# A change to a kernel

A Trainium2 kernel in raw Bass. Each change is traced through the code before it is run; then its result is given, and at the end why.

## The inputs

From the reference program:

~~~python
kernel_name = 'mk_decoder_postln_d2_seqx_r4_5a7e97'
~~~

The reference program's inputs, by name, type and shape:

~~~text
x: float32 [8, 256, 256]
ctx_1024: float32 [8, 256, 256]
L0_attn_in_proj: float32 [256, 64]
L0_attn_out_proj: float32 [64, 256]
L0_attn_frequencies: float32 [64]
L0_attn_decays: float32 [64]
L0_attn_ss_W: float32 [256, 256]
L0_attn_ss_b: float32 [256]
L0_attn_gate_W: float32 [256, 256]
L0_attn_gate_b: float32 [256]
L0_attn_fin_W: float32 [256, 256]
L0_attn_fin_b: float32 [256]
L0_xattn_Wq: float32 [256, 256]
L0_xattn_Wk: float32 [256, 256]
L0_xattn_Wv: float32 [256, 256]
L0_xattn_Wo: float32 [256, 256]
L0_ffn_w_up: float32 [8, 1024, 256]
L0_ffn_w_down: float32 [8, 256, 1024]
L0_ffn_b_up: float32 [8, 1024]
L0_ffn_b_down: float32 [8, 256]
L0_ffn_w_router: float32 [8, 256]
L1_attn_w_qkv: float32 [256, 768]
L1_xattn_Wq: float32 [256, 256]
L1_xattn_bq: float32 [256]
L1_xattn_Wk: float32 [256, 256]
L1_xattn_bk: float32 [256]
L1_xattn_Wv: float32 [256, 256]
L1_xattn_bv: float32 [256]
L1_xattn_Wo: float32 [256, 256]
L1_xattn_bo: float32 [256]
L1_ffn_rw1: float32 [256, 256]
L1_ffn_rb1: float32 [256]
L1_ffn_rw2: float32 [256, 8]
L1_ffn_rb2: float32 [8]
L1_ffn_we1: float32 [8, 256, 1024]
L1_ffn_be1: float32 [8, 1024]
L1_ffn_we2: float32 [8, 1024, 256]
L1_ffn_be2: float32 [8, 256]
~~~

## The kernel

This version passes the check below. Parts that the changes do not touch are left out, as marked.

~~~python
from contextlib import ExitStack
import numpy as np
import concourse.bass as bass
from concourse import mybir
F32 = mybir.dt.float32
BF16 = mybir.dt.bfloat16
I32 = mybir.dt.int32
U32 = mybir.dt.uint32
ALU = mybir.AluOpType
ACT = mybir.ActivationFunctionType
AX = mybir.AxisListType
P = 128
B, S, D = 8, 256, 256
N = B * S
NT = N // P
QT = S // P
KC = D // P
NH, DK = 16, 16
HP = NH // 2
# ... lines 20 to 22 left out
E, U, TOPK = 8, 1024, 2
UC = U // P
# ... lines 25 to 28 left out
STEP = 16
class Core:
    def __init__(self, nc, stack):
        self.nc = nc
        self.stack = stack
# ... lines 34 to 39 left out
    def sb(self, name, shape, dtype=F32):
        return self.stack.enter_context(self.nc.sbuf_tensor(name, shape, dtype))
    def ps(self, name, shape=(P, 512), dtype=F32):
        return self.stack.enter_context(self.nc.psum_tensor(name, list(shape), dtype))
    def sem(self, name):
        self.sems.append(self.nc.alloc_semaphore(name))
        return self.sems[-1]
def fold(ap, n):
    return ap.rearrange("p (n c) -> p n c", n=n)
def spread(ap, n, axis):
    shape = list(ap.shape)
    shape.insert(axis, n)
    return ap.unsqueeze(axis).broadcast_to(shape)
def batch_of(x_all, i):
    step = QT * D // STEP
    return x_all[:, bass.ds(i * step, QT * D)]
# ... lines 56 to 58 left out
def wait_reuse(engine, sem, value):
    if not (isinstance(value, int) and value <= 0):
        engine.wait_ge(sem, value)
def each_batch(engine, body, last=(B - 1) * STEP):
    body(0)
    with engine.Fori(STEP, last + 1, STEP) as i:
        body(i)
class Norm:
# ... lines 67 to 72 left out
        self.summed = core.sem(f"{tag}_summed")
# ... lines 74 to 77 left out
        self.done = core.sem(f"{tag}_done")
        self.carrier = core.sem(f"{tag}_norm_carrier")
    def vector_moments(self, nc, dve, i):
        dve.wait_ge(self.summed, i + STEP)
        for qt in range(QT):
# ... lines 83 to 86 left out
        for qt in range(QT):
            last = nc.vector.bn_aggr(self.moments[:, qt, :], self.stats[:, qt, :])
        last.then_inc(self.moments_ready, STEP)
    def pool_rstd(self, nc, pool, i, minus_half):
        pool.wait_ge(self.moments_ready, i + STEP)
        nc.gpsimd.tensor_scalar(self.var[:, :], self.moments[:, :, 1], EPS, None, ALU.add)\
            .then_inc(self.var_ready, STEP)
        pool.wait_ge(self.var_ready, i + STEP)
        nc.gpsimd.tensor_tensor(self.rstd[:, :], self.var[:, :], minus_half[:, 0:QT], ALU.pow)\
            .then_inc(self.rstd_ready, STEP)
    def vector_scale(self, nc, dve, i, x_all, batch=None):
        dve.wait_ge(self.rstd_ready, i + STEP)
        for qt in range(QT):
            last = nc.vector.tensor_scalar(tile_of(x_all, i if batch is None else batch, qt),
                                           self.y[:, qt, :], self.moments[:, qt, 0:1],
                                           self.rstd[:, qt:qt + 1],
                                           ALU.subtract, ALU.mult)
        last.then_inc(self.done, STEP)
def kernel_spectrum(nc, a, g, mx):
    with ExitStack() as stack:
        core = Core(nc, stack)
# ... lines 108 to 122 left out
        const = core.sb("const", [P, 4 * P + 3 + NH // KC])
# ... lines 124 to 126 left out
        loaded = core.sem("p0_loaded")
# ... lines 128 to 133 left out
        with nc.Block() as block:
            @block.sync
            def _(sp):
                sp.dma_start(mode[:, 0:1], a["decays"]).then_inc(loaded, 16)
                sp.dma_start(mode[:, 1:2], a["frequencies"]).then_inc(loaded, 16)
                sp.dma_start(lag[:, :], a["lag"]).then_inc(loaded, 16)
                sp.dma_start(w_in[:, :], a["in_projT"]).then_inc(loaded, 16)
                sp.dma_start(w_out[:, :], a["out_proj"]).then_inc(loaded, 16)
                mx.load_transforms(sp, a)
                mx.load_weights(sp, a)
# ... lines 144 to 162 left out
            def _(dve):
# ... lines 164 to 191 left out
                nc.vector.tensor_tensor(modes[:, :], wave[:, :], decay_env[:, :], ALU.mult).then_inc(v, 1)
                dve.wait_ge(spec_done, 1)
                half = KC * D
                nc.vector.tensor_copy(mx.spec_re[:, :], re_ps[:, 0:half])
                nc.vector.tensor_copy(mx.spec_re2[:, :], re_ps[:, 0:half])
                nc.vector.tensor_copy(mx.spec_im[:, :], im_ps[:, 0:half]).then_inc(v, 1)
# ... lines 198 to 215 left out
            def _(pool):
                nc.gpsimd.memset(g.minus_half[:, :], -0.5)
                nc.gpsimd.memset(g.minus_one[:, :], -1.0)
                nc.gpsimd.memset(g.ones16[:, :], 1.0)
                nc.gpsimd.memset(g.ones_row[:, :], 1.0)
                pool.wait_ge(g.const_loaded, 16)
                nc.gpsimd.tensor_copy(g.ident[:, :], const[:, 0:P])
                nc.gpsimd.tensor_copy(g.ident16[:, :], const[:, 0:P])
                nc.gpsimd.tensor_copy(g.before16[:, :], const[:, P:2 * P])
                for h in range(2):
                    nc.gpsimd.tensor_copy(g.causal16[:, h, :], const[:, 2 * P:3 * P])
                nc.gpsimd.tensor_copy(g.pair_mask[:, :], const[:, 3 * P:3 * P + 2])
# ... lines 228 to 233 stand in the diff
        xb = core.sb("m_xb", [P, QT, D])
        xT = core.sb("m_xT", [P, KC, S])
        prod = core.sb("m_prod", [P, 4, KC * D])
        yf = core.sb("m_yf", [P, NF, D])
        yT = core.sb("m_yT", [P, KC, S])
        ssT = core.sb("m_ssT", [P, KC, S])
        gateT = core.sb("m_gateT", [P, KC, S])
        mixT = core.sb("m_mixT", [P, KC, S])
        xr = core.sb("m_xr", [P, QT, D])
        norm = Norm(core, "m")
        ps_xT, ps_re, ps_im, ps_gate, ps_y, ps_ss, ps_out = (core.ps(f"m_ps{n}") for n in range(7))
        xb_ready, xT_ps, xT_ready, u_ps, prod_ready, yf_ready = (
            core.sem(f"m_{n}") for n in ("xb_ready", "xT_ps", "xT_ready", "u_ps", "prod_ready", "yf_ready"))
        gate_ps, gate_ready, y_ps, yT_ready, ss_ps, ss_ready, mix_ready, out_ps, xr_ready = (
            core.sem(f"m_{n}") for n in ("gate_ps", "gate_ready", "y_ps", "yT_ready", "ss_ps", "ss_ready",
                                         "mix_ready", "out_ps", "xr_ready"))
        last_base = (B - 1) * STEP
        with nc.Block() as block:
            @block.sync
            def _(sp):
                load_later(sp)
            @block.gpsimd
            def _(pool):
# ... lines 257 to 263 left out
                def back(i):
                    wait_reuse(pool, norm.summed, i)
                    nc.gpsimd.tensor_tensor(xr[:, :, :], fold(batch_of(g.x_all, i), QT),
                                            spread(mx.fin_b[:, :], QT, 1), ALU.add).then_inc(xr_ready, STEP)
                pool.wait_ge(g.x_loaded, 16)
                pool.wait_ge(mx.loaded, mx.loads)
# ... lines 270 to 278 left out
            def _(pe):
                def front(j):
                    pe.wait_ge(xb_ready, j + STEP)
# ... lines 282 to 303 left out
                def inverse(i):
# ... lines 305 to 320 left out
                def project(i):
# ... lines 322 to 342 left out
            def _(act):
                def take(j):
                    act.wait_ge(xT_ps, j + STEP)
                    wait_reuse(act, gate_ps, j)
                    nc.scalar.activation(xT[:, :, :], fold(ps_xT[:, :], KC), ACT.Copy).then_inc(xT_ready, STEP)
# ... lines 348 to 376 left out
            def _(dve):
                def take(j):
                    wait_reuse(dve, u_ps, j)
                    nc.vector.tensor_copy(xb[:, :, :].rearrange("p t c -> p (t c)"), batch_of(g.x_all, j))\
                        .then_inc(xb_ready, STEP)
# ... lines 382 to 395 left out
                def back(i, following=None):
                    dve.wait_ge(out_ps, i + STEP)
                    dve.wait_ge(xr_ready, i + STEP)
                    wait_reuse(dve, norm.done, i)
                    nc.vector.tensor_tensor(norm.y[:, :, :], fold(ps_out[:, :], QT), xr[:, :, :], ALU.add)\
                        .then_inc(norm.summed, STEP)
# ... lines 402 to 406 left out
                dve.wait_ge(mx.loaded, mx.loads)
                take(0)
                spectrum(0)
                take(STEP)
                def batch(i):
                    spectrum(i + STEP)
                    mix(i)
                    back(i, i + 2 * STEP)
                each_batch(dve, batch, last_base - 2 * STEP)
                spectrum(last_base)
                mix(last_base - STEP)
# ... lines 418 to 423 stand in the diff
    HALF = UNITS // KC
    PAIRS = HP // KC
    GROUP = 1 if top else PAIRS
    PROBS = 2 if top else 4
    TURNED = 2 * GROUP
    LAG = 1 if top else 2
    AHEAD = 2 if top else 3
    def unit(u):
        u %= UNITS
        return u // HALF, u // PAIRS % QT, u % PAIRS
    def keys(qt):
        return qt + 1 if causal else QT
    with ExitStack() as stack:
        core = Core(nc, stack)
        xb = core.sb(f"{tag}_xb", [P, QT, D])
        xT = core.sb(f"{tag}_xT", [P, KC, S])
        cT = core.sb(f"{tag}_cT", [P, KC, S]) if cross else xT
        qT = core.sb(f"{tag}_qT", [P, KC, S])
        kz = core.sb(f"{tag}_kz", [P, KC, 2 if top else NH // KC, S])
        val = core.sb(f"{tag}_val", [P, QT, HP * 4 * DK])
# ... lines 444 to 449 left out
        inverse = core.sb(f"{tag}_inverse", [P, PROBS, 2])
        neg_max = core.sb(f"{tag}_neg_max", [P, 4, 2])
        ctxT = core.sb(f"{tag}_ctxT", [P, KC, S])
# ... lines 453 to 460 left out
        carrier = core.sem(f"{tag}_carrier")
        bq_ready = core.sem(f"{tag}_bq_ready")
        norm = Norm(core, tag)
# ... lines 464 to 466 left out
        j_bank = [core.ps(f"{tag}_j{n}") for n in range(2)]
        (xb_ready, cT_loaded, xT_ps, xT_ready, q_ready, qk_ps, k_ready, v_ps, v_ready, s_ps, s_read, max_ready,
         topk_ready, top_step, neg_ready, kept_ready, dropped_ready, subtracted, inverse_ready, p_ready, tp_ps,
         pt_ready, av_ps, ctx_ready, o_ps, residual_ready, val_zeroed, bk_ready) = (
            core.sem(f"{tag}_{n}") for n in (
# ... lines 472 to 475 left out
        last_base = (B - 1) * STEP
        def probT(u):
            if top:
                return turned_weights[:, u % TURNED, :, :, :]
            _, qt, j = unit(u)
# ... lines 481 to 483 left out
        def o_bank(m):
            return o_banks[m][:, 0:S] if len(o_banks) == KC else o_banks[0][:, m * S:(m + 1) * S]
        def batches(engine, body):
            body(0, 0, True, False)
            assert (B - 2) % AHEAD == 0
            with engine.Fori(STEP, last_base - AHEAD * STEP + 1, AHEAD * STEP) as i:
                for n in range(AHEAD):
                    body(i + n * STEP if n else i, (n + 1) % AHEAD, False, False)
            body(last_base, (B - 1) % AHEAD, False, True)
        with nc.Block() as block:
            @block.sync
            def _(sp):
                def load(j):
                    wait_reuse(sp, v_ps, j)
                    b_rows = KC * P // STEP
                    src = a["ctxT"][bass.ds(j * b_rows, KC * P), :]
                    sp.dma_start(cT[:, :, :], src.rearrange("(k p) s -> p k s", p=P)).then_inc(cT_loaded, 16)
# ... lines 501 to 506 left out
            def _(pool):
                def take(j):
                    wait_reuse(pool, xT_ps, j)
                    nc.gpsimd.tensor_copy(xb[:, :, :].rearrange("p t c -> p (t c)"), batch_of(g.x_all, j))\
                        .then_inc(xb_ready, STEP)
                def residual(i):
# ... lines 513 to 538 left out
                def body(i, n, first, last):
# ... lines 540 to 550 left out
            def _(pe):
                def turn_x(j):
                    pe.wait_ge(xb_ready, j + STEP)
                    wait_reuse(pe, v_ready, j)
                    for k in range(KC):
                        for t in range(QT):
                            last = nc.tensor.transpose(j_bank[1][:, k * S + t * P:k * S + (t + 1) * P],
                                                       xb[:, t, k * P:(k + 1) * P], g.ident[:, :])
                    last.then_inc(xT_ps, STEP)
# ... lines 560 to 575 left out
                def project_v(j, m, t):
# ... lines 577 to 588 left out
                def score(i, n, u):
                    m, qt, j = unit(u)
# ... lines 591 to 595 left out
                    seen = keys(qt) * P
                    out = fold(s_bank(n, u)[:, :], 2)[:, :, 0:seen]
                    if top:
                        rows = slice(32 * j, 32 * j + 32)
                        moving = kz[rows, m, :, 0:seen]
                    else:
                        rows = slice(0, P)
# ... lines 603 to 700 left out
                def take_x(j):
                    act.wait_ge(xT_ps, j + STEP)
                    wait_reuse(act, v_ps, j)
                    nc.scalar.activation(xT[:, :, :], fold(j_bank[1][:, :], KC), ACT.Copy)\
                        .then_inc(xT_ready, STEP)
# ... lines 706 to 775 left out
                def context(i, m):
                    act.wait_ge(av_ps, i + (m + 1) * HALF)
                    if m == 0:
                        wait_reuse(act, o_ps, i)
                    nc.scalar.activation(ctxT[:, m, :], o_bank(m), ACT.Copy).then_inc(ctx_ready, HALF)
# ... lines 781 to 822 left out
                def maxima(i, n, u):
                    seen = keys(unit(u)[1]) * P
                    dve.wait_ge(s_ps, i + u + 1)
                    nc.vector.tensor_reduce(neg_max[:, u % 4, :], fold(s_bank(n, u)[:, :], 2)[:, :, 0:seen],
                                            AX.X, ALU.max, negate=True).then_inc(max_ready, 1)
# ... lines 828 to 859 left out
                def add(i):
                    dve.wait_ge(o_ps, i + STEP)
                    dve.wait_ge(residual_ready, i + STEP)
                    nc.vector.tensor_tensor(norm.y[:, :, :], fold(j_bank[0][:, :], QT), norm.y[:, :, :], ALU.add)\
                        .then_inc(norm.summed, STEP)
# ... lines 865 to 899 left out
        core = Core(nc, stack)
        xb = core.sb(f"{tag}_xb", [P, 2, QT, D])
        xT = core.sb(f"{tag}_xT", [P, 2, KC, S])
# ... lines 903 to 905 left out
        xb_ready, xT_ps, xT_ready, hid_ps, hid_ready, logit_ps, logit_ready, x_stored = (
            core.sem(f"{tag}_{n}") for n in ("xb_ready", "xT_ps", "xT_ready", "hid_ps", "hid_ready", "logit_ps",
                                             "logit_ready", "x_stored"))
        with nc.Block() as block:
            @block.sync
            def _(sp):
                w.load(sp)
                sp.dma_start(x_rows.rearrange("(t p) c -> p t c", p=P), fold(g.x_all[:, :], NT))\
                    .then_inc(x_stored, 16)
                sp.dma_start(r.bias_up[:, :], w.b_up.broadcast_to([P, E * U])).then_inc(r.bias_loaded, 16)
                sp.wait_ge(x_stored, 16)
# ... lines 917 to 988 left out
                def take(i, s):
                    wait_reuse(dve, xT_ps, i - STEP)
                    nc.vector.tensor_copy(xb[:, s, :, :].rearrange("p t c -> p (t c)"), batch_of(g.x_all, i))\
                        .then_inc(xb_ready, STEP)
# ... lines 993 to 1018 left out
        core = Core(nc, stack)
        top8 = core.sb(f"{tag}_top8", [P, NT, 8])
        index = core.sb(f"{tag}_index", [P, NT, 8], U32)
# ... lines 1022 to 1027 left out
        tiles = core.sb(f"{tag}_tiles", [P, 6, E])
# ... lines 1029 to 1033 left out
        at = core.sb(f"{tag}_at", [P, 3, TOPK * NT])
# ... lines 1035 to 1040 left out
        v, exp_ready, count_ps, hot_ready, placed_ready, token_ps = (
            core.sem(f"{tag}_{n}") for n in ("vector_step", "exp_ready", "count_ps", "hot_ready",
                                             "placed_ready", "token_ps"))
# ... lines 1044 to 1056 left out
            def _(act):
                act.wait_ge(v, 2)
                nc.scalar.activation(gap[:, 1, :], gap[:, 0, :], ACT.Exp).then_inc(exp_ready, 1)
# ... lines 1060 to 1156 left out
def expert_phase(nc, g, tag, r, b_down, x_rows, ys, func):
    with ExitStack() as stack:
        core = Core(nc, stack)
        xg = core.sb(f"{tag}_xg", [P, D])
        xgT = core.sb(f"{tag}_xgT", [P, KC, P])
        index = core.sb(f"{tag}_index", [P, 1], U32)
# ... lines 1163 to 1166 left out
        raw = core.sb(f"{tag}_raw", [P, U])
# ... lines 1168 to 1174 left out
        carrier, index_ready, raw_ready = (core.sem(f"{tag}_{n}") for n in ("carrier", "index_ready",
                                                                            "raw_ready"))
# ... lines 1177 to 1179 left out
        CH = U // 512
        last_tile = ROUTED - 1
        with nc.Block() as block:
# ... lines 1183 to 1213 left out
            def _(sp):
                sp.dma_start(bias_down[:, :], b_down.broadcast_to([P, E * D])).then_inc(bias_down_loaded, 16)
            @block.tensor
            def _(pe):
                def take(j):
                    pe.wait_ge(xg_loaded, (j + 1) * 16)
                    wait_reuse(pe, xgT_ready, j)
                    for k in range(KC):
                        last = nc.tensor.transpose(x_bank[:, k * P:(k + 1) * P], xg[:, k * P:(k + 1) * P],
                                                   g.ident[:, :])
                    last.then_inc(xgT_ps, 1)
# ... lines 1225 to 1279 left out
            def _(dve):
                def take(j):
                    dve.wait_ge(xgT_ps, j + 1)
                    wait_reuse(dve, up_ps, j * CH)
                    nc.vector.tensor_copy(xgT[:, :, :], fold(x_bank[:, 0:KC * P], KC)).then_inc(xgT_ready, 1)
                def turned(j):
                    for c in range(CH):
# ... lines 1287 to 1289 left out
                        half = UC // CH
# ... lines 1291 to 1325 left out
def combine_phase(nc, g, tag, r, ys, twice, out):
    with ExitStack() as stack:
        core = Core(nc, stack)
        rows = core.sb(f"{tag}_rows", [P, 2, TOPK, QT, D])
# ... lines 1330 to 1333 left out
        loaded = [core.sem(f"{tag}_loaded{n}") for n in range(2)]
        stored = core.sem(f"{tag}_stored")
        per_batch = TOPK * 16
        with nc.Block() as block:
            @block.scalar
            def _(act):
                def load(j, s):
                    wait_reuse(act, norms[s].summed, (j - s * STEP) // 2)
                    for k in range(TOPK):
                        act.dma_start(rows[:, s, k, :, :], ys[bass.ds(j * (S // STEP) + k * N, S), :]
                                      .rearrange("(t p) c -> p t c", p=P)).then_inc(loaded[s], 16)
# ... lines 1345 to 1350 left out
            def _(pool):
                with pool.Fori(0, B // 2 * STEP, STEP) as half:
                    for norm in norms:
                        norm.pool_rstd(nc, pool, half, g.minus_half)
            @block.vector
            def _(dve):
                def weigh(p, s):
                    i, half, norm = p + s * STEP, p // 2, norms[s]
# ... lines 1359 to 1388 left out
            def _(sp):
                if out is not None:
                    def store(p):
                        for s in range(2):
                            sp.wait_ge(norms[s].done, p // 2 + STEP)
                            sp.dma_start(out[bass.ds((p + s * STEP) * (S // STEP), S), :]
                                         .rearrange("(t p) c -> p t c", p=P),
                                         fold(batch_of(g.x_all, p + s * STEP), QT)).then_inc(stored, 16)
# ... lines 1397 to 1399 left out
                    sp.wait_ge(stored, B * 16)
class Weights:
    def __init__(self, core, a, tag, mats=(), cols=(), rows=(), narrow=()):
        self.loaded = core.sem(f"{tag}_loaded")
        self.parts = []
        tiles = {}
# ... lines 1406 to 1415 left out
        self.loads = 16 * len(self.parts)
        self.wq, self.wk, self.wv, self.wo = (tiles.get(name) for name in ("wq", "wk", "wv", "wo"))
        self.bq, self.bk, self.bv, self.bo = (tiles.get(name) for name in ("bq", "bk", "bv", "bo"))
        self.router, self.rw1, self.rb1, self.rb2 = (tiles.get(name) for name in ("router", "rw1", "rb1", "rb2"))
    def load(self, queue):
        for tile, source in self.parts:
            queue.dma_start(tile, source).then_inc(self.loaded, 16)
class Routing:
    def __init__(self, core, layer):
# ... lines 1425 to 1428 left out
        self.tokens = core.sb(f"{tag}_tokens", [P, ROUTED], U32)
        self.results = core.sb(f"{tag}_results", [P, ROUTED], U32)
        self.bias_up = core.sb(f"{tag}_bias_up", [P, E * U])
        self.logits = core.sb(f"{tag}_logits", [P, NT, E])
        self.bias_loaded = core.sem(f"{tag}_bias_loaded")
class Shared:
    def __init__(self, nc, core, a):
        self.nc, self.a = nc, a
        self.x_all = core.sb("x_all", [P, NT * D])
        self.w_up = core.sb("w_up", [P, E * KC * U])
        self.w_down = core.sb("w_down", [P, E * UC * D])
        self.ident = core.sb("ident", [P, P])
        self.ident16 = core.sb("ident16", [P, P], BF16)
# ... lines 1442 to 1447 stand in the diff
        self.row = core.sb("row", [P, 1])
        self.minus_half = core.sb("minus_half", [P, QT])
        self.ones_row = core.sb("ones_row", [1, P])
        self.minus_one = core.sb("minus_one", [P, 2])
        self.x_loaded = core.sem("x_loaded")
        self.const_loaded = core.sem("const_loaded")
        self.experts_loaded = core.sem("experts_loaded")
    def load_experts(self, queue, up, down):
        for e in range(E):
            queue.dma_start(fold(self.w_up[:, e * KC * U:(e + 1) * KC * U], KC),
                            up[e].rearrange("(k p) u -> p k u", p=P)).then_inc(self.experts_loaded, 16)
            queue.dma_start(fold(self.w_down[:, e * UC * D:(e + 1) * UC * D], UC),
                            down[e].rearrange("(n p) c -> p n c", p=P)).then_inc(self.experts_loaded, 16)
class Mixer:
    def __init__(self, core):
# ... lines 1463 to 1473 left out
        self.dft_loaded = core.sem("dft_loaded")
        self.loaded = core.sem("mixer_loaded")
        self.loads = 7 * 16
# ... lines 1477 to 1479 left out
    def load_transforms(self, queue, a):
        queue.dma_start(fold(self.idft[:, :], NF), a["idft"].rearrange("(t p) f -> p t f", p=P))\
            .then_inc(self.loaded, 16)
    def load_weights(self, queue, a):
        for tile, name, n in ((self.gate_w, "gate_wT", KC), (self.ss_w, "ss_wT", KC), (self.fin_w, "fin_wT", KC)):
            queue.dma_start(fold(tile[:, :], n), a[name].rearrange("(t p) f -> p t f", p=P))\
                .then_inc(self.loaded, 16)
        queue.dma_start(self.ss_b[:, :], a["ss_b"]).then_inc(self.loaded, 16)
        queue.dma_start(self.gate_b[:, :], a["gate_b"]).then_inc(self.loaded, 16)
        queue.dma_start(self.fin_b[:, :], a["fin_b"].broadcast_to([P, D])).then_inc(self.loaded, 16)
def decoder(nc, a, out):
    x_rows = [nc.dram_tensor(f"x_rows{n}", (N, D), F32) for n in range(2)]
    ys = [nc.dram_tensor(f"ys{n}", (TOPK * N + P, D), F32) for n in range(2)]
    with ExitStack() as stack:
        core = Core(nc, stack)
        g = Shared(nc, core, a)
        with ExitStack() as first:
            w0 = Weights(Core(nc, first), a, "c0", mats=(("wq", "L0_wqT"), ("wk", "L0_wkT"),
                                                         ("wv", "L0_wvT"), ("wo", "L0_woT")))
            with ExitStack() as early:
                mx = Mixer(Core(nc, early))
                def load_later(sp):
                    w0.load(sp)
# ... lines 1503 to 1517 stand in the diff
                         cols=(("bq", "L1_bq"), ("bk", "L1_bk")), rows=(("bv", "L1_bv"), ("bo", "L1_bo")))
            attention_phase(nc, a, g, "c1", wc, cross=True, causal=False, top=True,
                            project=True, scale=DK ** -0.5, load_own=True)
        experts(nc, a, g, 1, x_rows[1], ys[1], out)
def experts(nc, a, g, layer, x_rows, ys, out):
    with ExitStack() as stack:
        core = Core(nc, stack)
        r = Routing(core, layer)
        if layer == 0:
            w = Weights(core, a, "t0", narrow=(("router", "L0_router"),))
# ... lines 1528 to 1536 left out
def _laid_out(i):
# ... lines 1538 to 1550 left out
    const = np.zeros((P, 4 * P + 3 + NH // KC), np.float32)
# ... lines 1552 to 1598 left out
~~~

## The check

Each version is built for the chip and then run in the instruction-level simulator with its race detector on. The run must end, and the outputs must be finite and agree with the reference within bounds. A version can fail by a data race, a semaphore race, a deadlock, NaN or inf, wrong values, a read of memory that it has not written, or a refusal by the build. The simulator fills memory that was never written with NaN and refuses most reads of bytes that still belong to an earlier tile.

## Change 1, to the kernel above

~~~diff
--- before.py
+++ after.py
@@ -228,6 +228,9 @@
                 nc.gpsimd.tensor_copy(g.head_mask[:, :], const[:, 3 * P + 2:3 * P + 2 + NH // KC])
                 nc.gpsimd.tensor_copy(g.iota[:, :], const[:, 3 * P + 2 + NH // KC:-1])
                 nc.gpsimd.tensor_copy(g.row[:, :], const[:, 4 * P + 2 + NH // KC:])
+                for h in range(2):
+                    nc.gpsimd.tensor_scalar(g.causalT16[:, h, :], const[:, 3 * P + 2 + NH // KC:-1],
+                                            const[:, 4 * P + 2 + NH // KC:], -1e30, ALU.is_lt, ALU.mult)
 def mixer_phase(nc, a, g, mx, load_later):
     with ExitStack() as stack:
         core = Core(nc, stack)
@@ -418,6 +421,426 @@
                 back(last_base - STEP)
                 mix(last_base)
                 back(last_base)
+def twin_attention(nc, a, g, tag, w, *, cross, causal, project, scale, load_own=False, prefetch=None):
+    PAIRS = 4
+    HALF = 2 * PAIRS
+    WIDE = 2 * DK
+    ORDER = ("s0", "t0", "t1", "s1")
+    BANKS = ((0, 1, 2, 3), (4, 5, 0, 1), (2, 3, 4, 5), (0, 1, 2, 3),
+             (4, 5, 0, 1), (2, 3, 4, 5), (0, 1, 2, 3), (0, 1, 4, 5))
+    def first_key(qt):
+        return (qt + 1) * P if causal else S
+    def first_query(kt):
+        return kt * P if causal else 0
+    with ExitStack() as stack:
+        core = Core(nc, stack)
+        xb = core.sb(f"{tag}_xb", [P, QT, D])
+        xT = core.sb(f"{tag}_xT", [P, KC, S])
+        cT = core.sb(f"{tag}_cT", [P, KC, S]) if cross else xT
+        both = core.sb(f"{tag}_both", [P, KC, 2, S])
+        alone = core.sb(f"{tag}_alone", [P, KC, 2, 2, S])
+        val = core.sb(f"{tag}_val", [P, QT, NH * WIDE])
+        probT = core.sb(f"{tag}_probT", [P, QT, PAIRS, 2, S])
+        neg_max = core.sb(f"{tag}_neg_max", [P, KC, 2 * QT, PAIRS])
+        left = core.sb(f"{tag}_left", [P, 2, 2 * QT, PAIRS])
+        pieces = core.sb(f"{tag}_pieces", [P, 2 * QT, P], BF16)
+        maxT = core.sb(f"{tag}_maxT", [P, 2, S], BF16)
+        raw = core.sb(f"{tag}_raw", [P, QT * S])
+        inverse = core.sb(f"{tag}_inverse", [P, KC, NH])
+        ctx = core.sb(f"{tag}_ctx", [P, QT, D])
+        ctxT = core.sb(f"{tag}_ctxT", [P, KC, S]) if project else None
+        norm = Norm(core, tag)
+        banks = [core.ps(f"{tag}_b{n}") for n in range(6)]
+        o_bank = core.ps(f"{tag}_o")
+        j_bank = core.ps(f"{tag}_j")
+        (xb_ready, cT_loaded, xT_ps, xT_ready, qk_ps, qk_ready, v_ps, v_ready, s_ps, max_ready, split, pieces_ready,
+         max_ps, maxT_ready, t_ps, exp_ready, av_ps, raw_ready, token_ps, inverse_ready, ctx_ready, ct_ps,
+         ctxT_ready, tail_ps, filled) = (
+            core.sem(f"{tag}_{n}") for n in (
+                "xb_ready", "cT_loaded", "xT_ps", "xT_ready", "qk_ps", "qk_ready", "v_ps", "v_ready", "s_ps",
+                "max_ready", "split", "pieces_ready", "max_ps", "maxT_ready", "t_ps", "exp_ready", "av_ps",
+                "raw_ready", "token_ps", "inverse_ready", "ctx_ready", "ct_ps", "ctxT_ready", "tail_ps", "filled"))
+        last_base = (B - 1) * STEP
+        def earlier(i, m):
+            return (i, 0) if m else (i - STEP, 1)
+        def batches(engine, body):
+            body(0, 0, False)
+            body(STEP, 1, False)
+            with engine.Fori(2 * STEP, last_base - STEP + 1, STEP) as i:
+                body(i, 2, False)
+            body(last_base, 2, True)
+        with nc.Block() as block:
+            @block.sync
+            def _(sp):
+                def load(j):
+                    wait_reuse(sp, v_ps, j)
+                    b_rows = KC * P // STEP
+                    src = a["ctxT"][bass.ds(j * b_rows, KC * P), :]
+                    sp.dma_start(cT[:, :, :], src.rearrange("(k p) s -> p k s", p=P)).then_inc(cT_loaded, 16)
+                if cross:
+                    each_batch(sp, load)
+                if prefetch is not None:
+                    sp.wait_ge(w.loaded, w.loads)
+                    prefetch(sp)
+            @block.gpsimd
+            def _(pool):
+                def take(j):
+                    wait_reuse(pool, xT_ps, j)
+                    nc.gpsimd.tensor_copy(xb[:, :, :].rearrange("p t c -> p (t c)"), batch_of(g.x_all, j))\
+                        .then_inc(xb_ready, STEP)
+                def split_maxima(i, m):
+                    base = i + m * HALF
+                    pool.wait_ge(max_ready, base + HALF)
+                    wait_reuse(pool, max_ps, base)
+                    nc.gpsimd.tensor_copy(pieces[:, :, 0:P:32], neg_max[:, m, :, :]).then_inc(split, 2)
+                    pool.wait_ge(split, base + 2)
+                    nc.gpsimd.tensor_tensor(left[:, 0, :, :], neg_max[:, m, :, :], pieces[:, :, 0:P:32],
+                                            ALU.subtract).then_inc(split, 2)
+                    pool.wait_ge(split, base + 4)
+                    nc.gpsimd.tensor_copy(pieces[:, :, 1:P:32], left[:, 0, :, :]).then_inc(split, 2)
+                    pool.wait_ge(split, base + 6)
+                    nc.gpsimd.tensor_tensor(left[:, 1, :, :], left[:, 0, :, :], pieces[:, :, 1:P:32],
+                                            ALU.subtract).then_inc(split, 2)
+                    pool.wait_ge(split, base + 8)
+                    nc.gpsimd.tensor_copy(pieces[:, :, 2:P:32], left[:, 1, :, :]).then_inc(pieces_ready, HALF)
+                def residual(i):
+                    pool.wait_ge(ctx_ready, i + STEP)
+                    wait_reuse(pool, norm.done, i)
+                    nc.gpsimd.tensor_tensor(norm.y[:, :, :], ctx[:, :, :], fold(batch_of(g.x_all, i), QT), ALU.add)\
+                        .then_inc(norm.summed, STEP)
+                take(0)
+                nc.gpsimd.memset(pieces[:, :, :], 0.0).then_inc(filled, 1)
+                nc.gpsimd.memset(val[:, :, :], 1.0).then_inc(filled, 1)
+                pool.wait_ge(filled, 2)
+                def body(i, age, last):
+                    if not last:
+                        take(i + STEP)
+                    if project and age > 1:
+                        norm.pool_rstd(nc, pool, i - 2 * STEP, g.minus_half)
+                    split_maxima(i, 0)
+                    if not project and age > 0:
+                        residual(i - STEP)
+                    split_maxima(i, 1)
+                    if not project and age > 0:
+                        norm.pool_rstd(nc, pool, i - STEP, g.minus_half)
+                batches(pool, body)
+                if project:
+                    norm.pool_rstd(nc, pool, last_base - STEP, g.minus_half)
+                else:
+                    residual(last_base)
+                norm.pool_rstd(nc, pool, last_base, g.minus_half)
+            @block.tensor
+            def _(pe):
+                def turn_x(j):
+                    pe.wait_ge(xb_ready, j + STEP)
+                    for k in range(KC):
+                        for t in range(QT):
+                            last = nc.tensor.transpose(j_bank[:, k * S + t * P:k * S + (t + 1) * P],
+                                                       xb[:, t, k * P:(k + 1) * P], g.ident[:, :])
+                    last.then_inc(xT_ps, STEP)
+                def project_qk(j, m):
+                    for k in range(KC):
+                        nc.tensor.matmul(j_bank[:, 0:S], w.wq[:, k * D + m * P:k * D + (m + 1) * P],
+                                         xT[:, k, :], start=k == 0, stop=k == KC - 1)
+                    for k in range(KC):
+                        last = nc.tensor.matmul(j_bank[:, S:2 * S], w.wk[:, k * D + m * P:k * D + (m + 1) * P],
+                                                cT[:, k, :], start=k == 0, stop=k == KC - 1)
+                    last.then_inc(qk_ps, HALF)
+                def project_v(j):
+                    for t in range(QT):
+                        for k in range(KC):
+                            last = nc.tensor.matmul(j_bank[:, t * D:(t + 1) * D], cT[:, k, t * P:(t + 1) * P],
+                                                    w.wv[:, k * D:(k + 1) * D], start=k == 0, stop=k == KC - 1)
+                    last.then_inc(v_ps, STEP)
+                def bank_free(i, m, name, j):
+                    at = m * 4 + ORDER.index(name)
+                    n = at - 1
+                    while BANKS[at][j] not in BANKS[n % 8]:
+                        n -= 1
+                    user, member = ORDER[n % 4], BANKS[n % 8].index(BANKS[at][j])
+                    base, half = (i if n >= 0 else i - STEP), n % 8 // 4
+                    if user[0] == "s":
+                        wait_reuse(pe, max_ready, base + half * HALF + int(user[1]) * PAIRS + member + 1)
+                    else:
+                        base, half = earlier(base, half)
+                        wait_reuse(pe, exp_ready, base + half * HALF + int(user[1]) * PAIRS + member + 1)
+                    return banks[BANKS[at][j]]
+                def score(i, m, qt):
+                    seen = first_key(qt)
+                    if qt == 0:
+                        pe.wait_ge(qk_ready, i + (m + 1) * HALF)
+                    used = []
+                    for j in range(PAIRS):
+                        rows = slice(32 * j, 32 * j + 32)
+                        used.append(fold(bank_free(i, m, f"s{qt}", j)[:, :], 2))
+                        last = nc.tensor.matmul(used[j][:, :, 0:seen], both[rows, m, 0, qt * P:(qt + 1) * P],
+                                                alone[rows, m, :, 1, 0:seen], start=True, stop=not causal)
+                        if not causal:
+                            last.then_inc(s_ps, 1)
+                    if causal:
+                        for j in range(PAIRS):
+                            nc.tensor.matmul(used[j][:, :, qt * P:(qt + 1) * P], g.ident16[:, :],
+                                             g.causal16[:, :, :], start=False, stop=True).then_inc(s_ps, 1)
+                def turn_maxima(i, m):
+                    pe.wait_ge(pieces_ready, i + (m + 1) * HALF)
+                    for c in range(2 * QT):
+                        last = nc.tensor.matmul(j_bank[:, c * P:(c + 1) * P], pieces[:, c, :], g.ident16[:, :],
+                                                start=True, stop=True)
+                    last.then_inc(max_ps, HALF)
+                def mirror(i, m, kt, at):
+                    seen = first_query(kt)
+                    used = []
+                    for j in range(PAIRS):
+                        rows = slice(32 * j, 32 * j + 32)
+                        used.append(fold(bank_free(at[0], at[1], f"t{kt}", j)[:, :], 2))
+                        nc.tensor.matmul(used[j][:, :, seen:S], both[rows, m, 1, kt * P:(kt + 1) * P],
+                                         alone[rows, m, :, 0, seen:S], start=True, stop=False)
+                    if causal:
+                        for j in range(PAIRS):
+                            nc.tensor.matmul(used[j][:, :, kt * P:(kt + 1) * P], g.ident16[:, :],
+                                             g.causalT16[:, :, :], start=False, stop=False)
+                    if kt == 0:
+                        pe.wait_ge(maxT_ready, i + (m + 1) * HALF)
+                    for j in range(PAIRS):
+                        rows = slice(32 * j, 32 * j + 32)
+                        nc.tensor.matmul(used[j][:, :, seen:S], g.ones16[rows, :], maxT[rows, :, seen:S],
+                                         start=False, stop=True).then_inc(t_ps, 1)
+                def gather(i, m, kt):
+                    seen = first_query(kt)
+                    pe.wait_ge(exp_ready, i + m * HALF + (kt + 1) * PAIRS)
+                    if kt == 0:
+                        pe.wait_ge(v_ready, i + STEP)
+                        wait_reuse(pe, raw_ready, i + m * HALF)
+                    for t in range(2):
+                        for hh in range(4):
+                            head = m * HALF + t * 4 + hh
+                            last = nc.tensor.matmul(
+                                o_bank[32 * hh:32 * hh + 32, t * S + seen:(t + 1) * S],
+                                val[:, kt, head * WIDE:(head + 1) * WIDE],
+                                probT[:, kt, 2 * t + hh // 2, hh % 2, seen:S],
+                                start=kt == 0, stop=kt == QT - 1)
+                    last.then_inc(av_ps, PAIRS)
+                def to_tokens(i, m):
+                    pe.wait_ge(raw_ready, i + (m + 1) * HALF)
+                    for qt in range(QT):
+                        for t in range(2):
+                            c = (qt * 2 + t) * P
+                            last = nc.tensor.transpose(j_bank[:, c:c + P],
+                                                       raw[:, t * S + qt * P:t * S + (qt + 1) * P], g.ident[:, :])
+                    last.then_inc(token_ps, HALF)
+                def turn_context(i):
+                    pe.wait_ge(ctx_ready, i + STEP)
+                    for k in range(KC):
+                        for t in range(QT):
+                            last = nc.tensor.transpose(j_bank[:, k * S + t * P:k * S + (t + 1) * P],
+                                                       ctx[:, t, k * P:(k + 1) * P], g.ident[:, :])
+                    last.then_inc(ct_ps, STEP)
+                def tail(i):
+                    pe.wait_ge(ctxT_ready, i + STEP)
+                    for qt in range(QT):
+                        for k in range(KC):
+                            last = nc.tensor.matmul(j_bank[:, qt * D:(qt + 1) * D], ctxT[:, k, qt * P:(qt + 1) * P],
+                                                    w.wo[:, k * D:(k + 1) * D], start=k == 0, stop=k == KC - 1)
+                    last.then_inc(tail_ps, STEP)
+                turn_x(0)
+                pe.wait_ge(w.loaded, w.loads)
+                if cross:
+                    pe.wait_ge(cT_loaded, STEP)
+                pe.wait_ge(xT_ready, STEP)
+                project_qk(0, 0)
+                pe.wait_ge(filled, 2)
+                def body(i, age, last):
+                    score(i, 0, 0)
+                    if age > 0:
+                        if project and age > 1:
+                            pe.wait_ge(ctxT_ready, i - STEP)
+                        to_tokens(i - STEP, 0)
+                        pe.wait_ge(ctx_ready, i - STEP + HALF)
+                        turn_maxima(i - STEP, 1)
+                        mirror(i - STEP, 1, 0, (i, 0))
+                        if project and age > 1:
+                            tail(i - 2 * STEP)
+                        mirror(i - STEP, 1, 1, (i, 0))
+                    if project and age > 1:
+                        pe.wait_ge(norm.summed, i - STEP)
+                    project_qk(i, 1)
+                    score(i, 0, 1)
+                    if age > 0:
+                        gather(i - STEP, 1, 0)
+                        gather(i - STEP, 1, 1)
+                    pe.wait_ge(qk_ready, i + STEP)
+                    project_v(i)
+                    score(i, 1, 0)
+                    pe.wait_ge(v_ready, i + STEP)
+                    if age > 0:
+                        to_tokens(i - STEP, 1)
+                        pe.wait_ge(ctx_ready, i)
+                    turn_maxima(i, 0)
+                    mirror(i, 0, 0, (i, 1))
+                    if not last:
+                        turn_x(i + STEP)
+                    mirror(i, 0, 1, (i, 1))
+                    if not last:
+                        if cross:
+                            pe.wait_ge(cT_loaded, i + 2 * STEP)
+                        pe.wait_ge(xT_ready, i + 2 * STEP)
+                        project_qk(i + STEP, 0)
+                    score(i, 1, 1)
+                    gather(i, 0, 0)
+                    gather(i, 0, 1)
+                    if project and age > 0:
+                        if not last:
+                            pe.wait_ge(qk_ready, i + STEP + HALF)
+                        turn_context(i - STEP)
+                batches(pe, body)
+                if project:
+                    pe.wait_ge(ctxT_ready, last_base)
+                to_tokens(last_base, 0)
+                pe.wait_ge(ctx_ready, last_base + HALF)
+                turn_maxima(last_base, 1)
+                mirror(last_base, 1, 0, (B * STEP, 0))
+                if project:
+                    tail(last_base - STEP)
+                mirror(last_base, 1, 1, (B * STEP, 0))
+                gather(last_base, 1, 0)
+                gather(last_base, 1, 1)
+                if project:
+                    pe.wait_ge(norm.summed, last_base)
+                to_tokens(last_base, 1)
+                if project:
+                    turn_context(last_base)
+                    tail(last_base)
+            @block.scalar
+            def _(act):
+                if load_own:
+                    w.load(act)
+                def queries_keys(j, m):
+                    act.wait_ge(qk_ps, j + (m + 1) * HALF)
+                    wait_reuse(act, t_ps, j + (m + 1) * HALF - STEP)
+                    nc.scalar.activation(both[:, m, :, :], fold(j_bank[:, :], 2), ACT.Copy)
+                    for h in range(2):
+                        last = nc.scalar.activation(alone[:, m, h, :, :], fold(j_bank[:, :], 2), ACT.Copy,
+                                                    scale=g.pair_mask[:, h:h + 1])
+                    last.then_inc(qk_ready, HALF)
+                def maxima(i, m):
+                    act.wait_ge(max_ps, i + (m + 1) * HALF)
+                    wait_reuse(act, t_ps, i + m * HALF)
+                    nc.scalar.activation(maxT[:, :, :], fold(j_bank[:, :], 2), ACT.Copy).then_inc(maxT_ready, HALF)
+                def exponentials(i, m, kt, at):
+                    seen = first_query(kt)
+                    wait_reuse(act, av_ps, i + m * HALF + (kt + 1) * PAIRS - HALF)
+                    for j in range(PAIRS):
+                        act.wait_ge(t_ps, i + m * HALF + kt * PAIRS + j + 1)
+                        src = fold(banks[BANKS[at * 4 + ORDER.index(f"t{kt}")][j]][:, :], 2)
+                        nc.scalar.activation(probT[:, kt, j, :, seen:S], src[:, :, seen:S], ACT.Exp, scale=scale)\
+                            .then_inc(exp_ready, 1)
+                def raw_context(i, m):
+                    act.wait_ge(av_ps, i + (m + 1) * HALF)
+                    wait_reuse(act, token_ps, i + m * HALF)
+                    nc.scalar.activation(raw[:, :], o_bank[:, :], ACT.Copy).then_inc(raw_ready, HALF)
+                queries_keys(0, 0)
+                def body(i, age, last):
+                    for m in range(KC):
+                        if m or age > 0:
+                            b, half = earlier(i, m)
+                            maxima(b, half)
+                            exponentials(b, half, 0, m)
+                            exponentials(b, half, 1, m)
+                        if m == 0:
+                            queries_keys(i, 1)
+                        elif not last:
+                            queries_keys(i + STEP, 0)
+                        if m or age > 0:
+                            raw_context(b, half)
+                batches(act, body)
+                maxima(last_base, 1)
+                exponentials(last_base, 1, 0, 0)
+                exponentials(last_base, 1, 1, 0)
+                raw_context(last_base, 1)
+            @block.vector
+            def _(dve):
+                def maximum(i, m, qt, j):
+                    seen = first_key(qt)
+                    dve.wait_ge(s_ps, i + m * HALF + qt * PAIRS + j + 1)
+                    if qt == 0 and j == 0:
+                        wait_reuse(dve, pieces_ready, i + (m + 1) * HALF - STEP)
+                    src = fold(banks[BANKS[m * 4 + ORDER.index(f"s{qt}")][j]][:, :], 2)
+                    nc.vector.tensor_reduce(neg_max[:, m, qt:2 * QT:QT, j], src[:, :, 0:seen],
+                                            AX.X, ALU.max, negate=True).then_inc(max_ready, 1)
+                def take_x(j):
+                    dve.wait_ge(xT_ps, j + STEP)
+                    wait_reuse(dve, v_ps, j)
+                    nc.vector.tensor_copy(xT[:, :, :], fold(j_bank[:, :], KC)).then_inc(xT_ready, STEP)
+                def values(j):
+                    dve.wait_ge(v_ps, j + STEP)
+                    wait_reuse(dve, av_ps, j)
+                    nc.vector.tensor_copy(val[:, :, :].rearrange("p t (n c) -> p t n c", c=WIDE)[:, :, :, 0:DK],
+                                          j_bank[:, :].rearrange("p (t n c) -> p t n c", t=QT, c=DK))\
+                        .then_inc(v_ready, STEP)
+                def normalize(i, m):
+                    dve.wait_ge(token_ps, i + (m + 1) * HALF)
+                    tokens = j_bank[:, :].rearrange("p (n c) -> p n c", c=WIDE)
+                    nc.vector.reciprocal(inverse[:, m, :], tokens[:, :, DK]).then_inc(inverse_ready, HALF)
+                    dve.wait_ge(inverse_ready, i + (m + 1) * HALF)
+                    wait_reuse(dve, ct_ps if project else norm.summed, i)
+                    nc.vector.tensor_tensor(
+                        ctx[:, :, m * P:(m + 1) * P].rearrange("p t (n c) -> p t n c", c=DK),
+                        j_bank[:, :].rearrange("p (t n c) -> p t n c", t=QT, c=WIDE)[:, :, :, 0:DK],
+                        spread(fold(inverse[:, m, :], QT), DK, 3), ALU.mult).then_inc(ctx_ready, HALF)
+                def context(i):
+                    dve.wait_ge(ct_ps, i + STEP)
+                    wait_reuse(dve, tail_ps, i)
+                    nc.vector.tensor_copy(ctxT[:, :, :], fold(j_bank[:, :], KC)).then_inc(ctxT_ready, STEP)
+                def add(i):
+                    dve.wait_ge(tail_ps, i + STEP)
+                    wait_reuse(dve, norm.done, i)
+                    nc.vector.tensor_tensor(norm.y[:, :, :], fold(j_bank[:, :], QT), fold(batch_of(g.x_all, i), QT),
+                                            ALU.add).then_inc(norm.summed, STEP)
+                dve.wait_ge(filled, 2)
+                take_x(0)
+                def body(i, age, last):
+                    maximum(i, 0, 0, 0)
+                    if age > 0:
+                        normalize(i - STEP, 0)
+                    for j in range(1, PAIRS):
+                        maximum(i, 0, 0, j)
+                    if age > 1:
+                        if project:
+                            add(i - 2 * STEP)
+                            norm.vector_moments(nc, dve, i - 2 * STEP)
+                        else:
+                            norm.vector_scale(nc, dve, i - 2 * STEP, g.x_all)
+                    for j in range(PAIRS):
+                        maximum(i, 0, 1, j)
+                    values(i)
+                    maximum(i, 1, 0, 0)
+                    if age > 0:
+                        normalize(i - STEP, 1)
+                    for j in range(1, PAIRS):
+                        maximum(i, 1, 0, j)
+                    if not last:
+                        take_x(i + STEP)
+                    if project and age > 1:
+                        norm.vector_scale(nc, dve, i - 2 * STEP, g.x_all)
+                    for j in range(PAIRS):
+                        maximum(i, 1, 1, j)
+                    if age > 0:
+                        if project:
+                            context(i - STEP)
+                        else:
+                            norm.vector_moments(nc, dve, i - STEP)
+                batches(dve, body)
+                normalize(last_base, 0)
+                if project:
+                    add(last_base - STEP)
+                    norm.vector_moments(nc, dve, last_base - STEP)
+                norm.vector_scale(nc, dve, last_base - STEP, g.x_all)
+                normalize(last_base, 1)
+                if project:
+                    context(last_base)
+                    add(last_base)
+                norm.vector_moments(nc, dve, last_base)
+                norm.vector_scale(nc, dve, last_base, g.x_all)
 def attention_phase(nc, a, g, tag, w, *, cross, causal, top, project, scale,
                     load_own=False, prefetch=None):
     UNITS = QT * HP
@@ -1442,6 +1865,7 @@
         self.before16 = core.sb("before16", [P, P], BF16)
         self.ones16 = core.sb("ones16", [P, P], BF16)
         self.causal16 = core.sb("causal16", [P, 2, P], BF16)
+        self.causalT16 = core.sb("causalT16", [P, 2, P], BF16)
         self.pair_mask = core.sb("pair_mask", [P, 2])
         self.head_mask = core.sb("head_mask", [P, NH // KC])
         self.iota = core.sb("iota", [P, P])
@@ -1503,15 +1927,14 @@
                     g.load_experts(sp, a["L0_up"], a["L0_down"])
                 kernel_spectrum(nc, a, g, mx)
                 mixer_phase(nc, a, g, mx, load_later)
-            attention_phase(nc, a, g, "c0", w0, cross=True, causal=True, top=False, project=True,
-                            scale=DK ** -0.5)
+            twin_attention(nc, a, g, "c0", w0, cross=True, causal=True, project=True, scale=DK ** -0.5)
         experts(nc, a, g, 0, x_rows[0], ys[0], out)
         with ExitStack() as second:
             ws = Weights(Core(nc, second), a, "s1", mats=(("wq", "L1_wq"), ("wk", "L1_wk"), ("wv", "L1_wv")))
             def prefetch(sp):
                 g.load_experts(sp, a["L1_up"], a["L1_down"])
-            attention_phase(nc, a, g, "s1", ws, cross=False, causal=False, top=False, project=False,
-                            scale=D ** -0.5, load_own=True, prefetch=prefetch)
+            twin_attention(nc, a, g, "s1", ws, cross=False, causal=False, project=False,
+                           scale=D ** -0.5, load_own=True, prefetch=prefetch)
         with ExitStack() as third:
             wc = Weights(Core(nc, third), a, "c1", mats=(("wq", "L1_wqT"), ("wk", "L1_wkT"),
                                                          ("wv", "L1_wvT"), ("wo", "L1_woT")),
~~~

### Trace

1. The diff, in order.
 - Hunk 1: Pool writes `g.causalT16[:, h, :]` from `const` in `kernel_spectrum`.
 - Hunk 2: new `twin_attention`, with SBUF tiles `both`, `alone`, `val`, `probT`, `neg_max`, `left`, `pieces`, `maxT`, `raw`, `inverse`, `ctx`, `ctxT`; eight PSUM banks (6 + `o_bank` + `j_bank`); 25 semaphores plus those of Norm.
 - Hunk 3: allocates `causalT16`, 512 bytes per partition.
 - Hunk 4: phases c0 and s1 call `twin_attention`; c1 keeps `attention_phase`.

2. Mask. `const[:, 3P+2+NH//KC:-1]` has 512+3+8-1-(384+2+8)=128 columns, the source of `iota`; the scalar is the last column, the source of `row`. iota < row gives 1 times -1e30. In the mirror, partition is key and column is query; query < key is masked, which is right. The scalar column `const[:, 4P+2+8:]` is one column wide. The product of -1e30 fits bf16.

3. PSUM banks on PE. With BANKS rows s0(0,1,2,3), t0(4,5,0,1), t1(2,3,4,5), s1(0,1,2,3), then s0(4,5,0,1), t0(2,3,4,5), t1(0,1,2,3), s1(0,1,4,5). PE issue order in body: score(i,0,0), mirror(i-1,1,0), mirror 1, score(i,0,1), score(i,1,0), mirror(i,0,0), mirror(i,0,1), score(i,1,1). That matches at = 0 to 7. The scan takes the latest earlier user of a bank. For s0 at=0, bank 0: n=-1 is BANKS[7]=(0,1,4,5), s1, member 0, base i-STEP, half 1: `max_ready` ≥ i-16+8+4+0+1 = i-3. The count of maxima through unit 13 of the previous batch is i-16+13, which agrees. Bank 2: row 7 lacks it, row 6 has it: t1, member 2, half 1; `earlier(i-16,1)` gives (i-16,0), so `exp_ready` ≥ i-16+0+4+3 = i-9, exactly the exponential of (i-1,0,kt1,j2).
 For at=1 (t0 of (i-1,1)), bank 4: n=0 lacks it, n=-1 has it, s1 member 2: i-16+8+4+3 = i-1, which is correct. Bank 0 comes from s0 member 0: i+1, `maximum(i,0,0,0)`. For i=0, at=1 is never used; at=3 bank 0 scans n=2 (2,3,4,5), n=1 (4,5,0,1), giving t0, member 2, half 0, `earlier(0,0)` = (-16,1), value -16+8+0+3=-5, skipped. Yet at i=0 bank 0 was last used by s0 of the same batch, and its reader is `maximum(0,0,0,0)`. In body(0) PE issues score(0,0,0) and then project_qk(0,1), score(0,0,1) into banks 0–3. Does anything hold score(0,0,1) until the maxima of score(0,0,0) are read?

4. Follow that. `score(0,0,1)`: t0 covers banks 0 and 1, t1 covers 2 and 3, and all four waits are `exp_ready` ≥ -5, -4, and for t1 members 0,1: -16+8+4+1=-3, -2. All are ≤ 0 and `wait_reuse` skips them. `qt == 0` is false, so there is no `qk_ready` wait. Between the scores sits only `project_qk(0, 1)`, since age is 0. It contains no wait of its own; `pe.wait_ge(norm.summed...)` needs age > 1. So PE runs score(0,0,0), project_qk(0,1), score(0,0,1) with no wait between them.

5. DVE side: `maximum(0,0,0,j)` waits `s_ps` ≥ j+1 and reads bank j, quadrants all. PE increments `s_ps` at each mask matmul. After `s_ps` reaches 1 DVE starts reading bank 0 while PE proceeds to project_qk (4 matmuls into `j_bank`) and then writes bank 0 in score(0,0,1) with start=True. Nothing orders the read before the write. Semaphore waits on DVE for s_ps ≥ 1 do not hold PE. So a write-after-read on banks 0–3 is unordered at batch 0.

6. Does an indirect wait exist? The same project_qk(0,1) writes `j_bank`, which ACT's `queries_keys(0,0)` read before `qk_ready` 8; score(0,0,0) waits that. Nothing there involves `max_ready`. For middle batches the chain is different: at=3 of i waits on `exp_ready` of the t0/t1 users, whose own PE waits covered `max_ready` of s0. Only the absent t0/t1 in body(0) breaks the chain. The call is static: `body(0, 0, False)` passes i=0 as an int, so the skip is real.

7. The second half of body(0): score(0,1,0), at=4, banks 4,5,0,1. Bank 4: n=3 lacks it, n=2 has it, t1 negative, skipped; free at that time. Bank 0: s1 member 0, `max_ready` ≥ 5. That wait comes too late for the earlier overwrite. It does bound the damage to score(0,0,1).

8. Same-batch check of at=5 onward: t0 half 0 banks 2,3 come from s1 (members 2,3: `max_ready` ≥ 7, 8) and 4,5 from s0 half 1 (≥ 9, 10). DVE reaches those before normalize(0) demands tokens. Fine.

9. `j_bank` hand-offs. project_qk(0,1) follows qk_ready 8. project_v waits `qk_ready` ≥ 16. turn_maxima follows `v_ready`. turn_x(16) follows mirror(0,0,0), which waits `maxT_ready` 8. project_qk(16,0) waits `xT_ready` 32. At the next body, to_tokens(0,0) follows score(16,0,0), which waits `qk_ready` 24. These close.

10. Legality. `tensor_reduce` and `reciprocal` have one PSUM input; Pool touches SBUF only. Matmul fp32 `both` with bf16 mask in one group is as in the current score. `val` fill of 1.0 provides column DK. `pieces` zeros come before use through `filled`. Width of `c * P` slices ends at 512, within the bank. SBUF of `twin_attention`: `alone` 8 KiB, `val` 4 KiB, `probT` 16 KiB, the rest near 20 KiB; w_up and w_down take 128 KiB, x_all 16 KiB, and the total cannot be formed since Weights and the other lines are omitted.

11. Weighing. The unordered read of banks 0–3 by `maximum(0,0,0,j)` against score(0,0,1) stands on the printed lines in both calls; with causal=False the score has no mask matmul but the order is the same. The Trainium skill states PE and DVE run independently and that a shared bank and quadrant collides. A race detector that looks at ordering rather than timing would flag it in the first batch of c0, ahead of any value comparison. Everything else followed closes, except the space total. The forecast is a data race in PSUM.

Verdict before the run: it fails with a data race (chance of passing: 8 in 100).

### Result

The version failed with a data race.

~~~text
PsumBankConflict: PSUM bank conflict (core 0): DVE READ(c0_b0) and the earlier PE WRITE(c0_b0) both use PSUM bank 0, partitions 0-31, and nothing orders them: the earlier instruction is PE instruction #291 and engine DVE is only synchronized with PE instructions through #279.
Prior Instruction I-808 :  PE Matmult out=[dt.float32@c0_b0_set+128:[[512, 128], [256, 2], [1, 128]]] in=[dt.bfloat16@causal16_set:[[256, 128], [1, 256]], dt.bfloat16@ident16_set:[[128, 128], [1, 128]]] start_tensor_calc=False stop_tensor_calc=True tile_size=(128, 128) tile_position=(0, 0)  update:S[c0_s_ps]++1
Current Instruction I-1948 : DVE TensorReduce wait:S[c0_s_ps]>=1 out=[dt.float32@c0_neg_max_set:[[32, 128], [8, 2]]] in=[dt.float32@c0_b0_set:[[512, 128], [256, 2], [1, 128]]] op=AluOpType.max axis=AxisListType.X negate=True  update:S[c0_max_ready]++1
~~~

## Trying a fix

Steps 3 to 5: PE #291 is the bank 0 mask matmul of `score(0, 0, 1)`, DVE's read `maximum(0, 0, 0, 0)`. `bank_free` must pass over absent users: turns at batch 0, scores at `B * STEP` (129 awaited, 128 given). `gather` also reopens `o_bank` between accumulations.

~~~diff
--- before.py
+++ after.py
@@ -556,5 +556,6 @@
                     at = m * 4 + ORDER.index(name)
                     n = at - 1
-                    while BANKS[at][j] not in BANKS[n % 8]:
+                    absent = {0: (1, 2), B * STEP: (0,)}.get(i, ()) if isinstance(i, int) else ()
+                    while n in absent or BANKS[at][j] not in BANKS[n % 8]:
                         n -= 1
                     user, member = ORDER[n % 4], BANKS[n % 8].index(BANKS[at][j])
@@ -606,19 +607,19 @@
                         nc.tensor.matmul(used[j][:, :, seen:S], g.ones16[rows, :], maxT[rows, :, seen:S],
                                          start=False, stop=True).then_inc(t_ps, 1)
-                def gather(i, m, kt):
-                    seen = first_query(kt)
-                    pe.wait_ge(exp_ready, i + m * HALF + (kt + 1) * PAIRS)
-                    if kt == 0:
-                        pe.wait_ge(v_ready, i + STEP)
-                        wait_reuse(pe, raw_ready, i + m * HALF)
+                def gather(i, m):
+                    pe.wait_ge(exp_ready, i + (m + 1) * HALF)
+                    pe.wait_ge(v_ready, i + STEP)
+                    wait_reuse(pe, raw_ready, i + m * HALF)
                     for t in range(2):
                         for hh in range(4):
                             head = m * HALF + t * 4 + hh
-                            last = nc.tensor.matmul(
-                                o_bank[32 * hh:32 * hh + 32, t * S + seen:(t + 1) * S],
-                                val[:, kt, head * WIDE:(head + 1) * WIDE],
-                                probT[:, kt, 2 * t + hh // 2, hh % 2, seen:S],
-                                start=kt == 0, stop=kt == QT - 1)
-                    last.then_inc(av_ps, PAIRS)
+                            for kt in range(QT):
+                                seen = first_query(kt)
+                                last = nc.tensor.matmul(
+                                    o_bank[32 * hh:32 * hh + 32, t * S + seen:(t + 1) * S],
+                                    val[:, kt, head * WIDE:(head + 1) * WIDE],
+                                    probT[:, kt, 2 * t + hh // 2, hh % 2, seen:S],
+                                    start=kt == 0, stop=kt == QT - 1)
+                    last.then_inc(av_ps, HALF)
                 def to_tokens(i, m):
                     pe.wait_ge(raw_ready, i + (m + 1) * HALF)
@@ -667,6 +668,5 @@
                     score(i, 0, 1)
                     if age > 0:
-                        gather(i - STEP, 1, 0)
-                        gather(i - STEP, 1, 1)
+                        gather(i - STEP, 1)
                     pe.wait_ge(qk_ready, i + STEP)
                     project_v(i)
@@ -687,6 +687,5 @@
                         project_qk(i + STEP, 0)
                     score(i, 1, 1)
-                    gather(i, 0, 0)
-                    gather(i, 0, 1)
+                    gather(i, 0)
                     if project and age > 0:
                         if not last:
@@ -703,6 +702,5 @@
                     tail(last_base - STEP)
                 mirror(last_base, 1, 1, (B * STEP, 0))
-                gather(last_base, 1, 0)
-                gather(last_base, 1, 1)
+                gather(last_base, 1)
                 if project:
                     pe.wait_ge(norm.summed, last_base)
~~~

At batch 0 the second score now waits for `max_ready` 1 to 4. The closing mirrors wait for 125 to 128 and `exp_ready` 119 to 122, all of which arrive. Each `gather` group now ends before another start clears the written-bits of its bank and quadrant, and one step of 8 on `av_ps` satisfies both exponential waits. The remaining risks are an unseen race behind the first report and numerical error from the split maxima. Chance of passing: 77 in 100.

The patched version passed the check.

The pass confirms that the build and the race detector accept the patched version and that its values agree; it was not run on a chip. The patch cures the reported fault by real waits on `max_ready`. One run tested all hunks together, so neither the `B * STEP` entry nor the `gather` hunk is proven alone. `gather` gives up an overlap: its kt = 0 matmuls now wait for the kt = 1 exponentials too.

## Why change 1 failed

The deciding rule, in both the message and the Trainium skill's PSUM page, is that PE and DVE must not meet in one bank and quadrant. The page reports an error status and wrong reads when they overlap. The reported mask matmul writes other columns than DVE reads, but the start matmul before it in `score(0, 0, 1)` also overwrites the columns that `maximum(0, 0, 0, 0)` reads, so on a chip DVE could read the wrong scores. Whether the two overlap in time was not run. Before the change, c0 and s1 ran `attention_phase`, with its own bank waits, likely in the left-out lines.

The trace in hindsight. The forecast of the trace was right. Step 4 decided it with the skipped waits, and step 6 explained why later batches are protected. The message says nothing of later batches. The result settles the SBUF total left open in step 10: the version was not refused by the build and failed in the race detector.

The trace did not follow two other places, and no run tested either alone. At the end, the unpatched `mirror(last_base, 1, 0, (B * STEP, 0))` asks `bank_free` for a score of a ninth batch, which is never issued, so PE would wait for ever. The patched version skips n = 0 there.

In the unpatched `gather`, the t = 1 start at kt = 0 clears the quadrant bits of the t = 0 group before its kt = 1 matmul, which by the chip's rule then overwrites. The patched version finishes each group before the next one starts. Whether the check would have failed without that hunk was not run.

To carry over. Where a helper derives bank-reuse waits from a periodic table of users, evaluate it for the first batch and the drain after the last. Check that each user it names was really issued there, because an absent user turns the wait into a skipped one or one that no increment can meet.
